# A change to a kernel

A Trainium2 kernel in raw Bass. Each change is traced through the code before it is run; then its result is given, and at the end why.

## The inputs

From the reference program:

~~~python
kernel_name = 'mk_adaln_ffn_d1_seqx_r4_6d815f'
~~~

The reference program's inputs, by name, type and shape:

~~~text
x: float32 [64, 64, 256]
cond_512: float32 [64, 128]
L0_cond_down_project: float32 [256, 64]
L0_cond_down_gamma: float32 [128, 64]
L0_cond_down_beta: float32 [128, 64]
L0_cond_up_project: float32 [64, 256]
L0_cond_up_gamma: float32 [128, 256]
L0_cond_up_beta: float32 [128, 256]
L0_ffn_attn_norm_w: float32 [256]
L0_ffn_ffn_norm_w: float32 [256]
L0_ffn_qkv_w: float32 [256, 1536]
L0_ffn_qkv_b: float32 [1536]
L0_ffn_proj_w: float32 [1024, 256]
L0_ffn_proj_b: float32 [256]
L0_ffn_attn_sink: float32 [16]
L0_ffn_gate_w: float32 [256, 32]
L0_ffn_gate_b: float32 [32]
L0_ffn_W_up: float32 [32, 256, 512]
L0_ffn_W_down: float32 [32, 256, 256]
~~~

## The kernel

This version passes the check below. Parts that the changes do not touch are left out, as marked.

~~~python
import collections
from contextlib import ExitStack
import numpy as np
import concourse.bass as bass
from concourse import mybir
from concourse.alu_op_type import AluOpType as ALU
F32, I32, U32, BF16 = mybir.dt.float32, mybir.dt.int32, mybir.dt.uint32, mybir.dt.bfloat16
F32R = mybir.dt.float32r
ACT = mybir.ActivationFunctionType
AX = mybir.AxisListType
P = 128
NSEQ, T, D = 64, 64, 256
NTOK = NSEQ * T
CH = 64
H, KV, DH = 16, 4, 64
SINK_ROWS = 3 * 2
REP = H // KV
E, TOPK, DFF = 32, 4, 256
EPS = 1e-5
KC = D // P
# ... lines 21 to 24 left out
TPM = MT // P
NT = NTOK // P
NPAIR = REP + 1
LIST = NTOK + 4 * P
LT = LIST // P
LINE = 16
ROW = D + LINE
PAIRS = NTOK * TOPK
AHEAD = 1
NET = PAIRS // P + E - 1 + (AHEAD - 1)
# ... lines 35 to 38 left out
WE = KC * 2 * DFF + FC * D
NEG = -1e30
PRODUCTS = [(0, 0), (0, 1), (1, 0)]
CHUNK_PRODUCTS = [(c, a, b) for c in range(KC) for a, b in PRODUCTS]
ORDER = [REP, 0, 1, 2, 3]
NW, NU, NPAY, NG, NY, NC = 5, 3, 3, 10, 6, 4
ROWS_AHEAD = NG - 4
NPUT, NLATE = 2, 4
NP = 4
PARTS = NT // NP
NPICK = 5
BATCH = 8
NX, XSTEP = 4, 12
ORDERS = {
    "PE": ("""
        cond down up sums pair pair pair pair pair value down score up
    """, """
        score route_turn turn_prob score route_turn route_turn attend sums value project turn_prob
        pair route_turn score pair route_pick attend pair value project route_count pair pair
        turn_prob value attend value down project turn_prob score attend up project
    """, """
        route_turn route_turn score turn_prob route_turn score attend value route_turn project
        turn_prob route_pick value attend project route_turn route_count turn_prob route_turn score
        attend project turn_prob value attend route_turn project route_pick route_turn route_pick
# ... lines 63 to 92 stand in the diff
    """, """
        split split split split pair pair split split pair split split pair pair split put put put
        put put put put put split up split put put split put put put put put put
    """, """
        split split split split split put put put put split put split put put put put put split put
        put split put put put put put put put put put put put put split split split put put put put
        put put
# ... lines 100 to 117 left out
BANKS_OF = {"cond": 1, "down": 1, "up": KC + 1, "sums": 1, "pair": 2, "value": 1,
            "turn_prob": 2, "attend": 2, "project": 1, "route_turn": 1, "route_pick": 1, "route_count": 1}
GBANKS = 4
GROUPS = len(ROOTS)
TIMES = {"cond": 1, "weights": 1, "constants": 1, "load_middle": 1, "load_late": 1, "fill_before": NM, "down": NM, "relu": NM, "up": NM, "sums": NM, "apply": NM, "pair": NM * NPAIR,
         "move": NM * NPAIR, "load_x_t": NM, "root": GROUPS, "route_pick": GROUPS, "route_count": GROUPS,
         "route_list": GROUPS, "put": NT * TOPK, "split": 3 * E, "load_third": 3 * E, "store_third": 3 * E}
ROUTE = ("root", "route_turn", "route_pick", "route_count", "route_list", "pack", "tag", "put")
LEFT = ("store_x2", "store_third")
def steps_of(engine):
    start, period, end = (part.split() for part in ORDERS[engine])
    done, steps = collections.Counter(), []
    def take(step):
        k = done[step]
        if k < TIMES.get(step, NT):
            done[step] += 1
            steps.append((step, divmod(k, NPAIR) if step in ("pair", "move") else k))
# ... lines 135 to 140 left out
    own = set(start + period + end)
# ... lines 142 to 147 left out
    banks, used = {}, 0
    for step in steps_of("PE"):
        n = BANKS_OF.get(step[0], 0)
        banks[step] = [(used + b) % GBANKS for b in range(n)]
        used += n
    return banks
class Once:
    def __init__(self, engine):
        self.engine, self.passed = engine, {}
    def wait_ge(self, sem, value):
        if value > self.passed.get(sem.name, 0):
            self.engine.wait_ge(sem, value)
            self.passed[sem.name] = value
class Own:
    def __init__(self, sem):
        self.sem, self.count = sem, 0
    def mark(self, instruction):
        instruction.then_inc(self.sem, 1)
        self.count += 1
        return self.count
def by_seq(ap):
    return ap.rearrange("p (b s) -> p b s", s=T)
def program(nc, d):
    ctx = ExitStack()
    part1 = ExitStack()
    def sb(name, shape, dt=F32, stack=ctx):
        return stack.enter_context(nc.sbuf_tensor(name, shape, dt))
    def sem(name):
        return ctx.enter_context(nc.semaphore(name))
    lists = nc.dram_tensor("lists", (E * LIST + P, ROW), F32, kind="Internal").ap()
    lists_flat = lists.rearrange("r w -> (r w)")
    pick_rows = nc.dram_tensor("pick_rows", (PAIRS, D), F32, kind="Internal").ap()
    x2_rows = nc.dram_tensor("x2_rows", (NTOK, D), F32, kind="Internal").ap()
    w_parts = nc.dram_tensor("w_parts", (E, 2, P, WE), F32, kind="Internal").ap()
    ring = sb("ring", [P, RING * 2 * WE], F32R)
    ident = sb("ident", [P, P])
# ... lines 184 to 189 left out
    begun_slot = sb("begun_slot", [1, AHEAD], I32)
    def sb1(name, shape, dt=F32):
        return sb(name, shape, dt, part1)
    w_qk = sb1("w_qk", [P, 2, KC, NPAIR * 2, P], F32R)
    w_v = sb1("w_v", [P, 2, KC, KV * DH], F32R)
    w_o = sb1("w_o", [P, H * DH // P, D])
# ... lines 196 to 203 stand in the diff
    sink_left = sb1("sink_left", [P, 3, H])
    sink_part = sb1("sink_part", [P, 3])
    mask = sb1("mask", [P, 2, 8, T], BF16)
    w_down_ones = sb1("w_down_ones", [P, KC, P])
    w_up = sb1("w_up", [P, 2, D], F32R)
    ones_r = sb1("ones_r", [P, P], F32R)
# ... lines 210 to 234 left out
    v_s = [sb1(f"v_s{i}", [P, KV * DH]) for i in range(2)]
    prob = [sb1(f"prob{i}", [P, 16, T]) for i in range(2)]
    prob_t = fourth[:, 4 * MT:4 * MT + KV * REP * T].rearrange("p (g n) -> p g n", g=KV)
    stat = [sb1(f"stat{i}", [P, 5, 16]) for i in range(2)]
    beside = [sb1(f"beside{i}", [P, 2, 16, 2]) for i in range(2)]
    x2 = [sb1(f"x2_{i}", [P, TPM, D]) for i in range(2)]
# ... lines 241 to 243 left out
    sq_scrap = sb1("sq_scrap", [P, D], BF16)
# ... lines 245 to 258 left out
        space.rearrange("p (k n) -> p k n", n=ROW)
        for space in [q_space[:, k * SIZE:(k + 1) * SIZE] for k in range(NLATE - 1)] + [rot_space[:, 0:SIZE]]]
    start = prob[1][:, :, :].rearrange("p a k -> p (a k)")
    g_up, g_down, cond_t = start[:, 0:2 * D], start[:, 2 * D:2 * D + P], start[:, 640:640 + NSEQ]
    start_w = q_r[1][:, :, :, :].rearrange("p g a n -> p (g a n)")
    qk_size, v_size = KC * NPAIR * 2 * P, KC * KV * DH
# ... lines 265 to 270 stand in the diff
              for whole, parts, size in ((whole_qk, parts_qk, qk_size), (whole_v, parts_v, v_size))
              for c in range(KC)]
    part1.close()
    plan_space = x_t[:, :, :].rearrange("p c n -> p (c n)")
    tiles_f = [plan_space[:, i * E:(i + 1) * E] for i in range(2)]
    tiles_n = plan_space[:, 2 * E:3 * E]
# ... lines 277 to 281 left out
    first = sb("picks0", [P, NP, TOPK, D])
# ... lines 283 to 296 left out
    resid = sb("resid", [P, NT, D])
    rows_out = [sb(f"rows_out{i}", [P, D]) for i in range(NY)]
    picks = [first] + [sb(f"picks{i}", [P, NP, TOPK, D]) for i in range(1, NPICK)]
    x_rows = [picks[1][:, c, :, :] for c in range(NC)]
    gbank = [ctx.enter_context(nc.psum_tensor(f"gbank{i}", [P, 512], F32)) for i in range(GBANKS)]
    scores = ctx.enter_context(nc.psum_tensor("scores", [P, 4, 512], F32))
    front = [scores[:, 0, :], scores[:, 1, :], gbank[0][:, :], gbank[1][:, :]]
    back = [gbank[2][:, :], scores[:, 2, :], scores[:, 3, :], gbank[3][:, :]]
    plan_row = gbank[2][0:1, 0:2 * P]
    list_row = gbank[3][0:1, 0:2 * P]
    overlap_rows = scores[:, 2, 0:2 * P]
    s_vector = sem("s_vector")
    s_early, s_middle, s_late, s_fill, s_before = (sem(f"s_{n}") for n in ("early", "middle", "late", "fill", "before"))
    s_packed, s_tagged, s_plan_list = (sem(f"s_{n}") for n in ("packed", "tagged", "plan_list"))
    s_x_t = sem("s_x_t")
    s_rot = [sem(f"s_rot{i}") for i in range(3)]
    s_x2_row = [sem(f"s_x2_row{i}") for i in range(2 * TPM)]
    s_x_rows = [sem(f"s_x_rows{i}") for i in range(NC)]
    s_whole, s_lower_out = ([sem(f"{n}{i}") for i in range(NW)] for n in ("s_whole", "s_lower_out"))
    s_upper_out = [sem(f"s_upper_out{i}") for i in range(NU)]
    s_listed = [sem(f"s_listed{i}") for i in range(NPUT + NLATE)]
    s_rows_in = [sem(f"s_rows_in{i}") for i in range(NG)]
    s_put = [sem(f"s_put{i}") for i in range(NY)]
    s_weight = [sem(f"s_weight{i}") for i in range(RING)]
    s_wready, s_used, s_back, s_resid, s_out = (sem(f"s_{n}") for n in ("wready", "used", "back", "resid", "out"))
    s_picks = [sem(f"s_picks{i}") for i in range(NPICK)]
    (s_cond, s_down, s_up, s_ssq1, s_qk, s_v, s_scores, s_pt, s_pv, s_proj, s_x2_turn, s_gate,
     s_count) = (sem(f"s_{n}") for n in (
         "cond", "down", "up", "ssq1", "qk", "v", "scores", "pt", "pv", "proj", "x2_turn", "gate",
         "count"))
    s_plan_row, s_in_turn, s_ug, s_mid_turn = (
        sem(f"s_{n}") for n in ("plan_row", "in_turn", "ug", "mid_turn"))
    (s_c_in, s_d_mul, s_d_sum, s_u_mul, s_u_add, s_x0, s_scaled, s_w_split, s_consts_b, s_normed, s_h, s_q_mul,
     s_v_s, s_shift, s_norm, s_x2, s_glog, s_gsub, s_picked, s_filled, s_slot_i) = (
         sem(f"s_{n}") for n in (
             "c_in", "d_mul", "d_sum", "u_mul", "u_add", "x0", "scaled", "w_split", "consts_b", "normed", "h",
             "q_mul", "v_s", "shift", "norm", "x2", "glog", "gsub", "picked", "filled",
             "slot_i"))
# ... lines 335 to 341 stand in the diff
         "act", "sq", "w_upper", "log1", "rms1", "h_upper", "exp", "sinkexp", "prob_t", "y", "ssq2", "log2", "rms2", "x2_t", "gexp",
         "upper"))
    s_in_upper, s_silu, s_rows_out = (sem(f"s_{n}") for n in ("in_upper", "silu", "rows_out"))
    s_memset, s_u_sum, s_q_add, s_lower = (sem(f"s_{n}") for n in ("memset", "u_sum", "q_add", "lower"))
    ONES = 1
    early = [
        (cond_t[:, :], d["cond_t"]), (g_down[:, 0:CH], d["g_down"]), (g_down[:, CH:P], d["b_down"]),
        (g_up[:, 0:D], d["g_up"]), (g_up[:, D:2 * D], d["b_up"]),
        (w_down_ones[:, :, 0:CH], d["w_down"].rearrange("(c p) n -> p c n", p=P)),
        (whole_up, d["w_up"]),
    ]
    middle = [
        (norm1_w[:, :], d["norm1_w"]),
# ... lines 355 to 366 stand in the diff
        (tile_no[:, :], d["tile_no"]), (begun_slot[:, :], d["begun_slot"]),
    ]
    EARLY, MIDDLE, LATE = 16 * len(early), 16 * len(middle), 16 * len(late)
    FILL, BEFORE = 16 * (AHEAD + 1), 16 * E
    LAST = NT - 1
    put_at = [t % NPUT if t < NT - 2 * TPM else (NPUT + k if k < NLATE else (k - NLATE if k < NLATE + NPUT else k - NLATE))
# ... lines 373 to 377 left out
    def sync_program(e):
# ... lines 379 to 384 left out
        def store_x2(t):
            w.wait_ge(s_x2, t + 1)
            e.dma_start(x2_rows[t * P:(t + 1) * P, :], x2[t // TPM % 2][:, t % TPM, :]).then_inc(s_x2_row[t % (2 * TPM)], 16)
        def load_third(q):
            n, k = divmod(q, 3)
# ... lines 390 to 397 left out
        def store_third(q):
            n, k = divmod(q, 3)
# ... lines 400 to 419 left out
        def load_middle():
            for dst, src in middle[1::2]:
                e.dma_start(dst, src).then_inc(s_middle, 16)
# ... lines 423 to 463 left out
        w.wait_ge(s_proj, NT)
# ... lines 465 to 469 left out
        for k in range(2 * TPM):
            w.wait_ge(s_x2_row[(LAST - k) % (2 * TPM)], 16 * ((LAST - k) // (2 * TPM) + 1))
# ... lines 472 to 479 left out
        rows = e.value_load(all_out[0:1, 0:1], min_val=NY + 1, max_val=NET + NY)
        e.wait_ge(s_rows_out, rows)
# ... lines 482 to 493 left out
    def gpsimd_program(e):
# ... lines 495 to 506 left out
        def up(m):
            for c in range(KC):
# ... lines 509 to 511 left out
                e.tensor_tensor(t_mul[:, :], t_mul[:, :], t_add[:, :], ALU.add).then_inc(s_u_sum, 1)
            w.wait_ge(s_x_t, 16 * (m + 1))
            if m >= 2:
                w.wait_ge(s_proj, TPM * (m - 1))
            for c in range(KC):
                w.wait_ge(s_u_sum, KC * m + c + 1)
                e.tensor_tensor(x0_t[m % 2][:, c, :], tmp[1][2 * c][:, :], x_t[:, c, :], ALU.add).then_inc(s_x0, 1)
        def pair(m, nth):
# ... lines 520 to 534 left out
            e.tensor_tensor(out[1], by_seq(t[2][:, :]), by_seq(t[3][:, :]), ALU.add).then_inc(s_q_add, 1)
        def put(n):
# ... lines 537 to 540 left out
            w.wait_ge(s_packed, t + 1)
# ... lines 542 to 545 left out
        def split(q):
            upper, lower = w_upper[q % NU], w_third[q % NW]
            w.wait_ge(s_upper, q + 1)
            e.tensor_tensor(lower, lower.bitcast(F32), upper.bitcast(F32), ALU.subtract).then_inc(s_lower, 1)
# ... lines 550 to 566 left out
    def tensor_program(e):
# ... lines 568 to 573 left out
        def cond(banks):
# ... lines 575 to 582 left out
        def down(m, banks):
# ... lines 584 to 590 left out
        def up(m, banks):
# ... lines 592 to 597 left out
            e.matmul(take(banks[KC])[:, :], ones_r[:, :], act[:, :], start=True, stop=True).then_inc(s_up, 1)
# ... lines 599 to 608 left out
        def pair(m, nth, banks):
            j, i, done = ORDER[nth], m % 2, 4 * (NPAIR * m + nth)
            for o in range(2):
                bank = take(banks[o])
                for k, (c, x, y) in enumerate(CHUNK_PRODUCTS):
                    w.wait_ge(s_h, KC * m + c + 1)
                    w.wait_ge(s_w_split, c + 1)
                    ins = e.matmul(bank[:, :], w_qk[:, x, c, 2 * j + o, :], h_t[i][:, y, c, :],
                                   start=k == 0, stop=k == len(CHUNK_PRODUCTS) - 1)
                ins.then_inc(s_qk, 1)
                freed[banks[o]] = (s_q_mul, done + 2 + 2 * o)
# ... lines 620 to 630 stand in the diff
            m, s = divmod(t, TPM)
            i = m % 2
            w.wait_ge(s_consts_b, 1)
            if t >= 2:
                w.wait_ge(s_norm, t - 1)
            half = [slice(go * DH, (go + 1) * DH) for go in range(2)]
            out = [scores[:, 2 * (t % 2) + go, :].rearrange("p (c k) -> p c k", k=T) for go in range(2)]
            for go in range(2):
                e.matmul(out[go], mask_rows[:, :], mask[:, go, :, :], start=True, stop=False, skip_group_check=True)
# ... lines 640 to 642 left out
            for c in range(8):
                gp, a, b = c // 4, c // 2 % 2, c % 2
                at = slice((2 * s + b) * T, (2 * s + b + 1) * T)
                for go in range(2):
                    for h in range(2):
                        q_at = slice(2 * at.start + h * T, 2 * at.start + (h + 1) * T)
                        ins = e.matmul(out[go][h * T:(h + 1) * T, c, :], q_r[i][half[go], gp, a, q_at],
                                       k_r[i][half[go], gp, at], start=False, stop=c == 7, skip_group_check=True)
            ins.then_inc(s_scores, 1)
        def turn_prob(t, banks):
            pr = prob[t % 2]
            w.wait_ge(s_norm, t + 1)
            w.wait_ge(s_middle, MIDDLE)
            w.wait_ge(s_late, LATE)
            for hb in range(2):
                bank = take(banks[hb])
                for n in range(4):
                    at = hb * 4 + n
                    ins = e.transpose(bank[:, n * P:(n + 1) * P],
                                      pr[:, 2 * at:2 * at + 2, :].rearrange("p a k -> p (a k)"), ident[:, :])
                ins.then_inc(s_pt, 1)
                freed[banks[hb]] = (s_prob_t, 2 * t + hb + 1)
        def attend(t, banks):
            w.wait_ge(s_prob_t, 2 * t + 2)
            w.wait_ge(s_v_s, t + 1)
            out = [take(banks[b]) for b in range(2)]
            for gp in range(2):
                for b in range(2):
                    keys = slice(b * T, (b + 1) * T)
                    for go in range(2):
                        g = 2 * gp + go
                        ins = e.matmul(out[b][go * DH:(go + 1) * DH, gp * 256:(gp + 1) * 256],
                                       v_s[t % 2][keys, g * DH:(g + 1) * DH], prob_t[keys, 2 * go + gp, :], start=True, stop=True)
            ins.then_inc(s_pv, 1)
            for b in range(2):
                freed[banks[b]] = (s_y, 2 * t + b + 1)
        def project(t, banks):
            m, s = divmod(t, TPM)
            bank = take(banks[0])
            w.wait_ge(s_x0, KC * m + KC)
# ... lines 683 to 688 stand in the diff
                               start=False, stop=n == 2 * REP - 1, skip_group_check=True)
            ins.then_inc(s_proj, 1)
            freed[banks[0]] = (s_x2, t + 1)
        def route_turn(t, banks):
            m, s = divmod(t, TPM)
            w.wait_ge(s_x2, t + 1)
            bank = take(banks[0])
            for c in range(KC):
                ins = e.transpose(bank[:, c * P:(c + 1) * P], x2[m % 2][:, s, c * P:(c + 1) * P], ident[:, :])
            ins.then_inc(s_x2_turn, 1)
            freed[banks[0]] = (s_x2_t, t + 1)
        def route_pick(r, banks):
# ... lines 701 to 711 left out
        def route_count(r, banks):
# ... lines 713 to 716 left out
            e.matmul(bank[:, 0:n * E], earlier[:, :], picked[:, 0:n, :].rearrange("p s n -> p (s n)"), start=True,
                     stop=False, skip_group_check=True)
            for s in range(n):
                ins = e.matmul(bank[:, (s + 1) * E:(n + 1) * E].rearrange("p (s n) -> p s n", n=E), ones_b[:, :],
                               picked[:, s:s + 1, :].to_broadcast([P, n - s, E]), start=False, stop=s == n - 1,
                               skip_group_check=True)
            ins.then_inc(s_count, 1)
            freed[banks[0]] = (s_filled, r + 1)
        for name, k in steps_of("PE"):
            banks = banks_for.get((name, k))
            if name == "cond":
                cond(banks)
            elif name == "down":
                down(k, banks)
            elif name == "up":
                up(k, banks)
# ... lines 733 to 752 left out
        w.wait_ge(s_x2, NT)
# ... lines 754 to 768 left out
        _, at = nc.values_load_multi_w_load_instructions(
            begun_slot[0:1, 0:AHEAD], engines=[mybir.EngineType.PE], min_val=0, max_val=(RING - 1) * 2 * WE,
            skip_runtime_bounds_check_because="the table holds ring offsets")
# ... lines 772 to 821 left out
        w.wait_ge(s_v_s, NT)
# ... lines 823 to 858 left out
    def scalar_program(e):
# ... lines 860 to 863 left out
        for dst, src in middle[0::2]:
            e.dma_start(dst, src).then_inc(s_middle, 16)
        def cond():
            w.wait_ge(s_early, EARLY)
            e.activation(w_up[:, 0, :], whole_up, ACT.Copy).then_inc(s_up_upper, 1)
        def down(m):
# ... lines 870 to 873 left out
        def up(m):
# ... lines 875 to 878 left out
        def weights():
            for n, (whole, parts, at) in enumerate(chunks):
                w.wait_ge(s_scaled, n + 1)
                e.activation(parts[:, 0, at], whole[:, at], ACT.Copy).then_inc(s_w_upper, 1)
        def root2(r):
            m, lo, hi = ROOTS[r]
            w.wait_ge(s_ssq2, TPM * m + hi)
            e.activation(ssq[m % 2][:, lo:hi], ssq[m % 2][:, lo:hi], ACT.Ln, bias=eps[:, 0:1], scale=1.0 / D).then_inc(
# ... lines 887 to 898 left out
            e.activation(entry[pb][:, at, 0], pair_no[:, at], ACT.Identity, bias=pair_begin[:, r:r + 1])
            e.activation(entry[pb][:, at, 2].rearrange("p (s k) -> p s k", k=TOPK),
                         rms2[m % 2][:, lo:hi].unsqueeze(2).to_broadcast([P, hi - lo, TOPK]), ACT.Copy).then_inc(s_entry, 1)
        def norm1_sums(m, banks):
            bank = gbank[banks[0]]
            w.wait_ge(s_ssq1, m + 1)
            w.wait_ge(s_memset, ONES)
            e.activation(bank[:, :], bank[:, :], ACT.Ln, bias=eps[:, 0:1], scale=1.0 / D).then_inc(s_log1, 1)
            w.wait_ge(s_log1, m + 1)
            e.activation(bank[:, :], bank[:, :], ACT.Exp, scale=-0.5).then_inc(s_rms1, 1)
        def norm1_apply(m):
            for c in range(KC):
                w.wait_ge(s_normed, KC * m + c + 1)
                if m >= 2:
                    w.wait_ge(s_v, TPM * (m - 1))
                e.activation(h_t[m % 2][:, 0, c, :], tmp[0][c][:, :], ACT.Copy).then_inc(s_h_upper, 1)
        def softmax_a(t):
# ... lines 916 to 918 left out
            e.activation(st[:, 0, :], two[:, 0, :, 0], ACT.Relu).then_inc(s_top, 1)
            w.wait_ge(s_top, t + 1)
            e.activation(two[:, 1, :, 1], st[:, 0, :], ACT.Exp, scale=-1.0).then_inc(s_sinkexp, 1)
        def turn_prob(t, banks):
            for hb in range(2):
                w.wait_ge(s_pt, 2 * t + hb + 1)
                if t:
                    w.wait_ge(s_pv, t)
                e.activation(prob_t[:, 2 * hb:2 * hb + 2, :], gbank[banks[hb]][:, :].rearrange("p (g n) -> p g n", g=2),
                             ACT.Copy).then_inc(s_prob_t, 1)
        def attend(t, banks):
            w.wait_ge(s_pv, t + 1)
            if t:
                w.wait_ge(s_proj, t)
# ... lines 933 to 940 stand in the diff
            if m >= 2:
                w.wait_ge(s_rms2, m - 1)
            e.activation(sq_scrap[:, :], x2[m % 2][:, s, :], ACT.Square, accum_out=ssq[m % 2][:, s:s + 1]).then_inc(s_ssq2, 1)
        def route_turn(t, banks):
            at = slice(t % TPM * P, (t % TPM + 1) * P)
            w.wait_ge(s_x2_turn, t + 1)
            if ROOT_OF[t]:
                w.wait_ge(s_gate, ROOT_OF[t])
            e.activation(x2_t[:, :, at], gbank[banks[0]][:, 0:D].rearrange("p (c n) -> p c n", c=KC), ACT.Copy).then_inc(
                s_x2_t, 1)
        def route_pick(r):
# ... lines 952 to 963 left out
        def pack(t):
            m, s = divmod(t, TPM)
            w.wait_ge(s_x2, t + 1)
            put_rows_free(t)
            e.activation(put_rows[put_at[t]][:, :, 0:D], x2[m % 2][:, s, :].unsqueeze(1).to_broadcast([P, TOPK, D]),
                         ACT.Copy).then_inc(s_packed, 1)
        def tag(t):
# ... lines 971 to 973 left out
            w.wait_ge(s_entry, r + 1)
            e.activation(put_rows[put_at[t]][:, :, D:D + 4], entry[r % NPAY][:, s * TOPK:(s + 1) * TOPK, :],
                         ACT.Copy).then_inc(s_tagged, 1)
        def split(q):
# ... lines 978 to 981 left out
            e.activation(w_upper[q % NU], w_third[q % NW].bitcast(F32), ACT.Copy).then_inc(s_upper, 1)
        for name, k in steps_of("ACT"):
            banks = banks_for.get((name, k))
            if name == "cond":
                cond()
            elif name == "down":
                down(k)
            elif name == "up":
                up(k)
            elif name == "weights":
                weights()
            elif name == "sums":
                norm1_sums(k, banks)
            elif name == "apply":
                norm1_apply(k)
            elif name == "softmax_a":
                softmax_a(k)
            elif name == "turn_prob":
                turn_prob(k, banks)
# ... lines 1001 to 1007 stand in the diff
                route_turn(k, banks)
            elif name == "route_pick":
                route_pick(k)
            elif name == "pack":
                pack(k)
            elif name == "tag":
                tag(k)
            elif name == "split":
                split(k)
# ... lines 1017 to 1023 left out
        def turn_in(i):
            w.wait_ge(s_in_turn, i + 1)
            for c in range(KC):
                if c == 1 and i - 5 >= NY:
                    w.wait_ge(s_put[(i - 5) % NY], 16 * ((i - 5) // NY))
                ins = e.activation(in_parts[i % IN_BUFS][0][:, c, :], front[i % FRONTS][:, c * P:(c + 1) * P], ACT.Copy,
                                   scale=norm2_w[:, c:c + 1])
            ins.then_inc(s_in_upper, 1)
        def expert_up(i):
            w.wait_ge(s_ug, i + 1)
            e.activation(silu[i % 2][:, :], front[i % FRONTS][:, DFF:2 * DFF], ACT.Silu,
                         scale=rows_in[i % NG][:, D + 2:D + 3]).then_inc(s_silu, 1)
        def expert_down(i):
# ... lines 1037 to 1039 left out
            e.activation(rows_out[i % NY][:, :], back[i % BACKS][:, D:2 * D], ACT.Copy,
                         scale=rows_in[i % NG][:, D + 1:D + 2]).then_inc(s_rows_out, 1)
# ... lines 1042 to 1046 left out
        def load_rows(i):
            if i >= NG:
                w.wait_ge(s_rows_out, i - NG + 1)
            if i < AHEAD:
                rows = lists[i * LIST + P:i * LIST + 2 * P, :]
            else:
                rows = lists_flat[bass.ds(row_at[i // BATCH][i % BATCH], P * ROW)].rearrange("(p w) -> p w", w=ROW)
            e.dma_start(rows_in[i % NG][:, :], rows).then_inc(s_rows_in[i % NG], 16)
# ... lines 1055 to 1083 left out
        for c in range(PARTS):
            t = c * NP + NP - 1
            w.wait_ge(s_sum, c + 1)
            e.activation(resid[:, t, :], gbank[c % 2][:, 0:D], ACT.Copy).then_inc(s_summed, 1)
            w.wait_ge(s_summed, c + 1)
            e.dma_start(d["out"][t * P:(t + 1) * P, :], resid[:, t, :]).then_inc(s_out, 16)
    def vector_program(e):
        w, own = Once(e), Own(s_vector)
        def cond(banks):
# ... lines 1093 to 1097 left out
            e.tensor_copy(ones_r[:, :], ones[:, :])
            w.wait_ge(s_up_upper, 1)
            e.tensor_tensor(w_up[:, 1, :], whole_up, w_up[:, 0, :].bitcast(F32), ALU.subtract).then_inc(s_up_split, 1)
        def down(m, banks):
            bank = gbank[banks[0]]
# ... lines 1103 to 1108 left out
            e.tensor_tensor(by_seq(bank[0:CH, :]), by_seq(bank[0:CH, :]),
                            c_down[0:CH, seqs].unsqueeze(2).to_broadcast([CH, MS, T]), ALU.mult)
            e.tensor_tensor(by_seq(d_add[0:CH, :]), by_seq(bank[CH:P, :]),
                            c_down[CH:P, seqs].unsqueeze(2).to_broadcast([CH, MS, T]), ALU.mult).then_inc(s_d_mul, 1)
            w.wait_ge(s_d_mul, m + 1)
            e.tensor_tensor(d_sum[0:CH, :], bank[0:CH, :], d_add[0:CH, :], ALU.add).then_inc(s_d_sum, 1)
        def relu(m):
# ... lines 1116 to 1120 left out
            e.scalar_tensor_tensor(out=act[CH:P, :], in0=d_sum[0:CH, :], scalar=0.0, in1=act[0:CH, :].bitcast(F32),
                                   op0=ALU.max, op1=ALU.subtract).then_inc(s_act, 1)
        def up(m, banks):
# ... lines 1124 to 1127 left out
            for c in range(KC):
                t_mul, t_add = tmp[1][2 * c], tmp[1][2 * c + 1]
                w.wait_ge(s_up, (KC + 1) * m + c + 1)
                e.tensor_tensor(by_seq(t_mul[:, :]), by_seq(gbank[banks[c]][:, :]),
                                c_up[:, c, seqs].unsqueeze(2).to_broadcast([P, MS, T]), ALU.mult).then_inc(s_u_mul, 1)
                w.wait_ge(s_up, (KC + 1) * (m + 1))
                e.tensor_tensor(by_seq(t_add[:, :]), by_seq(gbank[banks[KC]][:, :]),
                                c_up[:, KC + c, seqs].unsqueeze(2).to_broadcast([P, MS, T]), ALU.mult).then_inc(s_u_add, 1)
        def weights():
            w.wait_ge(s_middle, MIDDLE)
            for n, (whole, parts, at) in enumerate(chunks):
                e.tensor_scalar(whole[:, at], whole[:, at], norm1_w[:, n % KC:n % KC + 1], None, ALU.mult).then_inc(s_scaled, 1)
            for n, (whole, parts, at) in enumerate(chunks):
# ... lines 1141 to 1148 stand in the diff
            e.tensor_copy(earlier[:, :], earlier_f[:, :])
            e.tensor_copy(mask_rows[:, :], mask_rows_f[:, :])
            e.tensor_copy(mask[0:T, :, :, :].rearrange("p g c k -> p (g c) k"),
                          causal_f[0:T, :].unsqueeze(1).to_broadcast([T, H, T]))
            at = slice(T, T + SINK_ROWS)
            part = own.mark(e.tensor_scalar(sink_b[at, 0, :], sink_rows[at, :], -1.0, None, ALU.mult))
            w.wait_ge(s_vector, part)
            left = own.mark(e.scalar_tensor_tensor(out=sink_left[at, 0, :], in0=sink_rows[at, :], scalar=-1.0,
                                                   in1=sink_b[at, 0, :], op0=ALU.mult, op1=ALU.subtract))
            w.wait_ge(s_vector, left)
            part = own.mark(e.tensor_copy(sink_b[at, 1, :], sink_left[at, 0, :]))
            w.wait_ge(s_vector, part)
            left = own.mark(e.tensor_tensor(sink_left[at, 1, :], sink_left[at, 0, :], sink_b[at, 1, :], ALU.subtract))
            w.wait_ge(s_vector, left)
            got = own.mark(e.tensor_scalar(sink_left[at, 2, :], sink_left[at, 1, :], sink_part[at, 2:3], None, ALU.mult))
            for k in range(2):
                w.wait_ge(s_vector, got)
                got = own.mark(e.scalar_tensor_tensor(out=sink_left[at, 2, :], in0=sink_b[at, k, :], scalar=sink_part[at, k:k + 1],
                                                      in1=sink_left[at, 2, :], op0=ALU.mult, op1=ALU.add))
# ... lines 1168 to 1170 left out
        def norm1_apply(m, banks):
            w.wait_ge(s_rms1, m + 1)
            for c in range(KC):
                e.tensor_tensor(tmp[0][c][:, :], x0_t[m % 2][:, c, :], gbank[banks[0]][:, :], ALU.mult).then_inc(s_normed, 1)
            for c in range(KC):
                w.wait_ge(s_h_upper, KC * m + c + 1)
                w.wait_ge(s_normed, KC * m + c + 1)
                e.tensor_tensor(h_t[m % 2][:, 1, c, :], tmp[0][c][:, :], h_t[m % 2][:, 0, c, :].bitcast(F32),
                                ALU.subtract).then_inc(s_h, 1)
        def pair(m, nth, banks):
# ... lines 1181 to 1183 left out
                w.wait_ge(s_q_add, NPAIR * m + nth - 1)
            else:
                w.wait_ge(s_h, KC * m + KC)
            for n, o, sine in ((0, 0, 0), (2, 0, 1), (1, 1, 1), (3, 1, 0)):
                w.wait_ge(s_qk, 2 * (NPAIR * m + nth) + o + 1)
                e.scalar_tensor_tensor(
# ... lines 1190 to 1200 stand in the diff
            w.wait_ge(s_scores, t + 1)
            rowmax = own.mark(e.tensor_reduce(two[:, 0, :, 0], score_view(t), axis=AX.X, op=ALU.max))
            w.wait_ge(s_vector, rowmax)
            e.scalar_tensor_tensor(out=score_view(t), in0=two[:, 0, :, 0].unsqueeze(2).to_broadcast([P, 16, T]), scalar=0.0,
                                   in1=score_view(t), op0=ALU.max, op1=ALU.subtract).then_inc(s_shift, 1)
        def softmax_b(t):
            st, pr, two = stat[t % 2], prob[t % 2], beside[t % 2]
            w.wait_ge(s_exp, t + 1)
            sums = own.mark(e.tensor_reduce(two[:, 1, :, 0], score_view(t), axis=AX.X, op=ALU.add))
            w.wait_ge(s_sinkexp, t + 1)
            w.wait_ge(s_vector, sums)
            sumexp = own.mark(e.tensor_reduce(st[:, 3, :], two[:, 1, :, :], axis=AX.X, op=ALU.add))
            w.wait_ge(s_vector, sumexp)
            inverse = own.mark(e.reciprocal(st[:, 4, :], st[:, 3, :]))
            w.wait_ge(s_vector, inverse)
            if t >= 2:
                w.wait_ge(s_pt, 2 * t - 2)
            else:
# ... lines 1219 to 1232 stand in the diff
            w.wait_ge(s_gate, r + 1)
            w.wait_ge(s_rms2, r + 1)
            if n > 2:
                scaled = own.mark(e.tensor_tensor(glog[:, 0:n, :], gbank[banks[0]][:, 0:n * E].rearrange("p (s n) -> p s n", n=E),
                                                  rms2[m % 2][:, lo:hi].unsqueeze(2).to_broadcast([P, n, E]), ALU.mult))
                w.wait_ge(s_vector, scaled)
                e.tensor_tensor(glog[:, 0:n, :], glog[:, 0:n, :], b_gate[:, :].unsqueeze(1).to_broadcast([P, n, E]),
                                ALU.add).then_inc(s_glog, 1)
            else:
                for s in range(n):
                    ins = e.scalar_tensor_tensor(
                        out=glog[:, s, :], in0=gbank[banks[0]][:, s * E:(s + 1) * E],
                        scalar=rms2[m % 2][:, lo + s:lo + s + 1], in1=b_gate[:, :], op0=ALU.mult, op1=ALU.add)
# ... lines 1246 to 1252 left out
            e.tensor_tensor(gexp[:, 0:n, :], top[:, 0:n, 0:TOPK], top[:, 0:n, 0:1].to_broadcast([P, n, TOPK]),
                            ALU.subtract).then_inc(s_gsub, 1)
# ... lines 1255 to 1262 left out
            with nc.allow_low_precision("sums of 0 and 1"):
                e.tensor_reduce(picked[:, 0:n, :], onehot[:, 0:n * TOPK, :].rearrange("p (s k) n -> p s n k", k=TOPK),
                                axis=AX.X, op=ALU.add).then_inc(s_picked, 1)
        ranked = {}
        def route_count(r, banks):
            bank, n = gbank[banks[0]], ROOTS[r][2] - ROOTS[r][1]
# ... lines 1269 to 1271 left out
            ranked[r] = own.mark(e.tensor_tensor(
                rank[:, 0:n, :], bank[:, 0:n * E].rearrange("p (s n) -> p s n", n=E),
                filled[:, :].unsqueeze(1).to_broadcast([P, n, E]), ALU.add))
            w.wait_ge(s_vector, ranked[r])
            e.tensor_tensor(filled[:, :], filled[:, :], bank[:, n * E:(n + 1) * E], ALU.add).then_inc(s_filled, 1)
        def route_list(r):
# ... lines 1278 to 1280 left out
            sums = own.mark(e.tensor_reduce(gsum[:, 0, 0:n], gexp[:, 0:n, :], axis=AX.X, op=ALU.add))
            w.wait_ge(s_vector, sums)
# ... lines 1283 to 1289 left out
            e.tensor_tensor(entry[pb][:, at, 1].rearrange("p (s k) -> p s k", k=TOPK), gexp[:, 0:n, :],
                            gsum[:, 1, 0:n].unsqueeze(2).to_broadcast([P, n, TOPK]), ALU.mult)
            w.wait_ge(s_vector, ranked[r])
            slots = own.mark(e.tensor_tensor(
                onehot[:, at, :].rearrange("p (s k) n -> p s k n", k=TOPK),
                onehot[:, at, :].rearrange("p (s k) n -> p s k n", k=TOPK),
                rank[:, 0:n, :].unsqueeze(2).to_broadcast([P, n, TOPK, E]), ALU.mult))
            w.wait_ge(s_vector, slots)
            slots = own.mark(e.tensor_reduce(slot_f[:, at], onehot[:, at, :], axis=AX.X, op=ALU.add))
            w.wait_ge(s_vector, slots)
            e.tensor_copy(slot_i[pb][:, at], slot_f[:, at]).then_inc(s_slot_i, 1)
        for name, k in steps_of("DVE"):
            banks = banks_for.get((name, k))
            if name == "cond":
                cond(banks)
            elif name == "down":
                down(k, banks)
            elif name == "relu":
                relu(k)
            elif name == "up":
                up(k, banks)
            elif name == "weights":
                weights()
            elif name == "constants":
                constants()
            elif name == "apply":
# ... lines 1316 to 1329 stand in the diff
                route_count(k, banks)
            elif name == "route_list":
                route_list(k)
        w.wait_ge(s_filled, GROUPS)
        got = own.mark(e.tensor_tensor(tiles_f[0][:, :], filled[:, :], list_base[:, :], ALU.subtract))
        e.tensor_tensor(step_to[:, 0:E - 1], filled[:, 1:E], filled[:, 0:E - 1], ALU.subtract)
        stepped = own.mark(e.tensor_scalar(step_to[:, E - 1:E], filled[:, E - 1:E], -1.0, float(E * LIST + P), ALU.mult, ALU.add))
        w.wait_ge(s_vector, got)
        got = own.mark(e.tensor_scalar(tiles_i[:, :], tiles_f[0][:, :], float(P - 1), None, ALU.add))
# ... lines 1339 to 1344 left out
        e.scalar_tensor_tensor(out=tiles_n[:, :], in0=expert_no[:, :], scalar=float(AHEAD - 1), in1=tiles_i[:, :],
                               op0=ALU.is_equal, op1=ALU.add)
        got = own.mark(e.tensor_copy(tiles_f[0][:, :], tiles_i[:, :]))
        steps_up = 0
        while 1 << steps_up < E:
# ... lines 1350 to 1353 left out
            got = own.mark(e.tensor_tensor(b[:, by:E], a[:, by:E], a[:, 0:E - by], ALU.add))
# ... lines 1355 to 1362 left out
        products = own.mark(e.tensor_tensor(
            ended_n[:, :, :], ended[:, :, :], tiles_n[:, :].unsqueeze(1).to_broadcast([P, 2, E]), ALU.mult))
        steps_to = own.mark(e.tensor_tensor(
            ended_to[:, :, :], ended[:, :, :], step_to[:, :].unsqueeze(1).to_broadcast([P, 2, E]), ALU.mult))
        of_expert = own.mark(e.tensor_reduce(of_tile[:, 0, :], ended[:, :, :], axis=AX.X, op=ALU.add))
        w.wait_ge(s_vector, products)
        got = own.mark(e.tensor_reduce(of_tile[:, 1, :], ended_n[:, :, :], axis=AX.X, op=ALU.add))
        w.wait_ge(s_vector, steps_to)
        last_row = own.mark(e.tensor_reduce(of_tile[:, 4, :], ended_to[:, :, :], axis=AX.X, op=ALU.add))
        w.wait_ge(s_vector, got)
        got = own.mark(e.tensor_tensor(of_tile[:, 1, :], tile_no[:, 0:2], of_tile[:, 1, :], ALU.subtract))
# ... lines 1374 to 1396 left out
        e.tensor_scalar(plan_slot[:, :], plan_f[:, :], float(2 * WE), None, ALU.mult).then_inc(s_plan, 1)
        e.tensor_scalar(plan_wait[:, :], plan_row, 1.0, None, ALU.add).then_inc(s_plan, 1)
        e.tensor_scalar(plan_list[:, :], list_row, float(ROW), None, ALU.mult).then_inc(s_plan_list, 1)
        e.tensor_scalar(all_out[:, :], ends[0:1, E - 1:E], float(AHEAD + NY), None, ALU.add)
        e.tensor_scalar(ring_wait[:, :], ends[0:1, :], float(AHEAD + 1), None, ALU.add).then_inc(s_ring_wait, 1)
# ... lines 1402 to 1415 left out
        def expert_mid(i):
            w.wait_ge(s_silu, i + 1)
            e.scalar_tensor_tensor(out=mid[i % MID_BUFS][:, :], in0=front[i % FRONTS][:, 0:DFF],
                                   scalar=rows_in[i % NG][:, D + 2:D + 3],
                                   in1=silu[i % 2][:, :], op0=ALU.mult, op1=ALU.mult).then_inc(s_mid, 1)
        def turn_mid(i):
# ... lines 1422 to 1426 left out
            e.tensor_tensor(lower[:, :, :], turned, upper[:, :, :].bitcast(F32), ALU.subtract).then_inc(s_mid_parts, 1)
        def residual(c):
            w.wait_ge(s_back, 16)
            w.wait_ge(s_x_rows[c % NC], 16 * (c // NC + 1))
            e.tensor_tensor(resid[:, c * NX:(c + 1) * NX, :], resid[:, c * NX:(c + 1) * NX, :], x_rows[c % NC],
                            ALU.add).then_inc(s_resid, 1)
# ... lines 1433 to 1445 left out
        for c in range(PARTS):
# ... lines 1447 to 1454 left out
            e.tensor_tensor(resid[:, at, :], resid[:, at, :], pk[:, 0:NP - 1, 0, :], ALU.add).then_inc(s_final, 1)
# ... lines 1456 to 1503 left out
def kernel(**inputs):
# ... lines 1505 to 1516 left out
    rows = np.concatenate([(REP * (2 * gp + go) + j) * DH + np.arange(DH)
# ... lines 1518 to 1547 left out
~~~

## The check

Each version is built for the chip and then run in the instruction-level simulator with its race detector on. The run must end, and the outputs must be finite and agree with the reference within bounds. A version can fail by a data race, a semaphore race, a deadlock, NaN or inf, wrong values, a read of memory that it has not written, or a refusal by the build. The simulator fills memory that was never written with NaN and refuses most reads of bytes that still belong to an earlier tile.

## Change 1, to the kernel above

~~~diff
--- before.py
+++ after.py
@@ -63,30 +63,29 @@
         route_count route_pick route_count route_count
     """),
     "DVE": ("""
-        cond down relu up weights apply pair pair pair pair pair value constants down relu softmax_a
-        up softmax_b
+        cond down relu up weights apply pair pair pair pair pair constants down relu softmax_a up
+        softmax_b
     """, """
-        softmax_a softmax_a softmax_b apply value project softmax_b pair pair route_pick pair
-        softmax_a value project route_count pair pair value route_list softmax_b value down project
-        relu softmax_a up softmax_b project
+        softmax_a softmax_a softmax_b apply softmax_b pair pair route_pick pair softmax_a
+        route_count pair pair route_list softmax_b down relu softmax_a up softmax_b
     """, """
-        softmax_a softmax_a value softmax_b project softmax_b value route_pick project route_count
-        route_list softmax_a softmax_b project value project route_pick route_count route_list
-        route_pick route_count route_list route_pick route_count route_list
+        softmax_a softmax_a softmax_b softmax_b route_pick route_count route_list softmax_a
+        softmax_b route_pick route_count route_list route_pick route_count route_list route_pick
+        route_count route_list
     """),
     "ACT": ("""
-        cond down up weights sums apply down softmax_a up
+        cond down up weights sums apply value down softmax_a up
     """, """
-        turn_prob route_turn split route_turn softmax_a attend route_turn sums apply softmax_a
-        turn_prob split project split root split route_turn pack split pack attend split split split
-        turn_prob softmax_a route_pick split attend split tag tag down turn_prob attend softmax_a
-        split project pack project split tag pack tag project up
+        turn_prob route_turn split route_turn softmax_a attend route_turn project sums apply
+        softmax_a value turn_prob split split root split route_turn pack split pack attend split
+        project split split value turn_prob softmax_a route_pick split attend split project tag tag
+        down value turn_prob attend softmax_a project split pack split tag pack tag up value
     """, """
-        route_turn route_turn turn_prob pack pack route_turn attend softmax_a pack split route_turn
-        root softmax_a split turn_prob split attend split route_turn route_pick split project
-        turn_prob tag attend tag softmax_a split project pack route_turn root split split project
-        tag turn_prob tag attend project root split route_turn pack route_pick root pack route_turn
-        split tag route_pick pack split tag route_pick pack tag tag split
+        route_turn route_turn turn_prob pack pack route_turn attend softmax_a project pack split
+        route_turn root softmax_a split value turn_prob split attend split project route_turn
+        route_pick split value turn_prob tag attend tag project softmax_a split pack route_turn root
+        split split tag value turn_prob tag attend root project split route_turn pack route_pick
+        root pack route_turn split tag route_pick pack split tag route_pick pack tag tag split
     """),
     "POOL": ("""
         up pair pair pair pair pair up
@@ -196,8 +195,8 @@
     w_gate = sb1("w_gate", [P, KC, E])
     norm1_w = sb1("norm1_w", [P, KC])
     b_qk = sb1("b_qk", [P, NPAIR * 2])
-    b_v = sb1("b_v", [P, KV * DH])
-    b_o = sb1("b_o", [P, D])
+    b_v = sb1("b_v", [P, KV * DH], F32R)
+    b_o = sb1("b_o", [P, D], F32R)
     b_gate = sb1("b_gate", [P, E])
     sink_rows = sb1("sink_rows", [P, H])
     sink_b = sb1("sink_b", [P, 2, H], BF16)
@@ -265,6 +264,9 @@
     whole_qk, whole_v = start_w[:, 0:qk_size], start_w[:, qk_size:qk_size + v_size]
     whole_up = start_w[:, qk_size + v_size:qk_size + v_size + D]
     earlier_f, causal_f, mask_rows_f = start[:, 704:704 + P], start[:, 832:832 + T], start[:, 896:896 + P]
+    v_rows, o_rows = b_v[:, :], b_o[:, :]
+    whole_b = [start_w[:, at:at + D] for at in (qk_size + v_size + D, qk_size + v_size + 2 * D)]
+    bias_parts = [start_w[:, i * D:(i + 1) * D] for i in range(3)]
     parts_qk = w_qk[:, :, :, :, :].rearrange("p h c b n -> p h (c b n)")
     parts_v = w_v[:, :, :, :].rearrange("p h c n -> p h (c n)")
     chunks = [(whole, parts, slice(c * (size // KC), (c + 1) * (size // KC)))
@@ -335,7 +337,7 @@
     (s_expert, s_ring_wait, s_plan, s_in_lower, s_mid, s_mid_parts, s_final) = (
         sem(f"s_{n}") for n in ("expert", "ring_wait", "plan", "in_lower", "mid", "mid_parts", "final"))
     s_sum, s_summed = sem("s_sum"), sem("s_summed")
-    s_entry, s_top = sem("s_entry"), sem("s_top")
+    s_entry, s_top, s_bias = sem("s_entry"), sem("s_top"), sem("s_bias")
     s_act_upper, s_up_upper, s_up_split = sem("s_act_upper"), sem("s_up_upper"), sem("s_up_split")
     (s_act, s_sq, s_w_upper, s_log1, s_rms1, s_h_upper, s_exp, s_sinkexp, s_prob_t, s_y, s_ssq2, s_log2, s_rms2, s_x2_t, s_gexp,
      s_upper) = (sem(f"s_{n}") for n in (
@@ -355,12 +357,12 @@
         (whole_qk.rearrange("p (c n) -> p c n", c=KC), d["w_qk"].rearrange("(c p) n -> p c n", p=P)),
         (b_qk[:, :], d["b_qk"]), (rope[:, :, :], d["rope"]),
         (whole_v.rearrange("p (c n) -> p c n", c=KC), d["w_v"].rearrange("(c p) n -> p c n", p=P)),
-        (b_v[:, :], d["b_v"]), (ident[:, :], d["ident"]),
+        (whole_b[0], d["b_v"]), (ident[:, :], d["ident"]),
     ]
     late = [
         (causal_f[0:T, :], d["causal"]), (mask_rows_f[:, :], d["mask_rows"]),
         (sink_rows[T:T + SINK_ROWS, :], d["sink"]), (sink_part[T:T + SINK_ROWS, :], d["sink_part"]),
-        (w_o[:, :, :], d["w_o"].rearrange("(c p) n -> p c n", p=P)), (b_o[:, :], d["b_o"]),
+        (w_o[:, :, :], d["w_o"].rearrange("(c p) n -> p c n", p=P)), (whole_b[1], d["b_o"]),
         (norm2_w[:, :], d["norm2_w"]), (w_gate[:, :, :], d["w_gate"].rearrange("(c p) n -> p c n", p=P)),
         (b_gate[:, :], d["b_gate"]), (earlier_f[:, :], d["earlier"]), (expert_no[:, :], d["expert_no"]),
         (list_base[:, :], d["list_begin"]), (filled[:, :], d["list_base"]), (pair_no[:, :], d["pair_no"]), (pair_begin[:, :], d["pair_begin"]),
@@ -620,11 +622,13 @@
         def value(t, banks):
             m, s = divmod(t, TPM)
             bank = take(banks[0])
+            w.wait_ge(s_bias, 1)
+            e.matmul(bank[:, 0:KV * DH], ones_r[:, :], v_rows, start=True, stop=False)
             for k, (c, x, y) in enumerate(CHUNK_PRODUCTS):
                 w.wait_ge(s_h, KC * m + c + 1)
                 w.wait_ge(s_w_split, KC + c + 1)
                 ins = e.matmul(bank[:, 0:KV * DH], h_t[m % 2][:, x, c, s * P:(s + 1) * P], w_v[:, y, c, :],
-                               start=k == 0, stop=k == len(CHUNK_PRODUCTS) - 1)
+                               start=False, stop=k == len(CHUNK_PRODUCTS) - 1)
             ins.then_inc(s_v, 1)
             freed[banks[0]] = (s_v_s, t + 1)
         def score(t):
@@ -683,6 +687,8 @@
             for c in range(KC):
                 e.matmul(bank[:, c * P:(c + 1) * P], x0_t[m % 2][:, c, s * P:(s + 1) * P], ident[:, :], is_transpose=True,
                          start=c == 0, stop=False, skip_group_check=True)
+            w.wait_ge(s_bias, 2)
+            e.matmul(bank[:, 0:D], ones_r[:, :], o_rows, start=False, stop=False, skip_group_check=True)
             w.wait_ge(s_y, 2 * t + 2)
             for n in range(2 * REP):
                 ins = e.matmul(bank[:, 0:D], y_t[:, n // REP, n % REP, :, :].rearrange("p b s -> p (b s)"), w_o[:, n, :],
@@ -933,8 +939,19 @@
             for b in range(2):
                 e.activation(y_t[:, :, :, b, :].rearrange("p g j s -> p (g j) s"),
                              gbank[banks[b]][:, :].rearrange("p (c s) -> p c s", s=T), ACT.Copy).then_inc(s_y, 1)
-        def project(t):
+        def value(t, banks):
+            w.wait_ge(s_v, t + 1)
+            if t >= 2:
+                w.wait_ge(s_pv, t - 1)
+            e.activation(v_s[t % 2][:, :], gbank[banks[0]][:, 0:KV * DH], ACT.Copy).then_inc(s_v_s, 1)
+        def project(t, banks):
             m, s = divmod(t, TPM)
+            w.wait_ge(s_proj, t + 1)
+            if m >= 2:
+                w.wait_ge(s_x2_row[t % (2 * TPM)], 16 * (t // (2 * TPM)))
+                w.wait_ge(s_x2_turn, t - 2 * TPM + 1)
+                w.wait_ge(s_packed, t - 2 * TPM + 1)
+            e.activation(x2[m % 2][:, s, :], gbank[banks[0]][:, 0:D], ACT.Copy).then_inc(s_x2, 1)
             w.wait_ge(s_x2, t + 1)
             if t:
                 w.wait_ge(s_ssq2, t)
@@ -1001,7 +1018,9 @@
             elif name == "attend":
                 attend(k, banks)
             elif name == "project":
-                project(k)
+                project(k, banks)
+            elif name == "value":
+                value(k, banks)
             elif name == "root":
                 root2(k)
             elif name == "route_turn":
@@ -1141,8 +1160,30 @@
                 w.wait_ge(s_w_upper, n + 1)
                 e.tensor_tensor(parts[:, 1, at], whole[:, at], parts[:, 0, at].bitcast(F32), ALU.subtract).then_inc(
                     s_w_split, 1)
+            w.wait_ge(s_w_split, len(chunks))
+            bias_rows(whole_b[0], v_rows)
+        def bias_rows(bias, rows):
+            first, second, left = bias_parts
+            part = own.mark(e.tensor_copy(first.bitcast(F32R), bias))
+            w.wait_ge(s_vector, part)
+            part = own.mark(e.tensor_tensor(left, bias, first, ALU.subtract))
+            w.wait_ge(s_vector, part)
+            part = own.mark(e.tensor_copy(second.bitcast(F32R), left))
+            w.wait_ge(s_vector, part)
+            part = own.mark(e.tensor_tensor(left.bitcast(F32R), left, second, ALU.subtract))
+            w.wait_ge(s_vector, part)
+            part = own.mark(e.tensor_scalar(first, first, ident[:, 0:1], None, ALU.mult))
+            w.wait_ge(s_vector, part)
+            part = own.mark(e.scalar_tensor_tensor(out=second, in0=second, scalar=ident[:, 1:2], in1=first, op0=ALU.mult,
+                                                   op1=ALU.add))
+            w.wait_ge(s_vector, part)
+            e.scalar_tensor_tensor(out=rows, in0=left, scalar=ident[:, 2:3], in1=second, op0=ALU.mult,
+                                   op1=ALU.add).then_inc(s_bias, 1)
         def constants():
             w.wait_ge(s_late, LATE)
+            w.wait_ge(s_middle, MIDDLE)
+            w.wait_ge(s_bias, 1)
+            bias_rows(whole_b[1], o_rows)
             w.wait_ge(s_memset, ONES)
             for c in range(KC):
                 e.tensor_scalar(w_gate[:, c, :], w_gate[:, c, :], norm2_w[:, c:c + 1], None, ALU.mult)
@@ -1190,11 +1231,6 @@
                     out=by_seq(t[n][:, :]), in0=by_seq(gbank[banks[o]][:, :]), scalar=b_qk[:, 2 * j + o:2 * j + o + 1],
                     in1=rope[:, trig + sine:trig + sine + 1, :].to_broadcast([P, MS, T]), op0=ALU.add,
                     op1=ALU.mult).then_inc(s_q_mul, 1)
-        def value(t, banks):
-            w.wait_ge(s_v, t + 1)
-            if t >= 2:
-                w.wait_ge(s_pv, t - 1)
-            e.tensor_tensor(v_s[t % 2][:, :], gbank[banks[0]][:, 0:KV * DH], b_v[:, :], ALU.add).then_inc(s_v_s, 1)
         def softmax_a(t):
             st, two = stat[t % 2], beside[t % 2]
             w.wait_ge(s_memset, ONES)
@@ -1219,14 +1255,6 @@
                 w.wait_ge(s_consts_b, 1)
             e.tensor_tensor(pr[:, :, :], score_view(t), st[:, 4, :].unsqueeze(2).to_broadcast([P, 16, T]),
                             ALU.mult).then_inc(s_norm, 1)
-        def project(t, banks):
-            m, s = divmod(t, TPM)
-            w.wait_ge(s_proj, t + 1)
-            if m >= 2:
-                w.wait_ge(s_x2_row[t % (2 * TPM)], 16 * (t // (2 * TPM)))
-                w.wait_ge(s_x2_turn, t - 2 * TPM + 1)
-                w.wait_ge(s_ssq2, t - 2 * TPM + 1)
-            e.tensor_tensor(x2[m % 2][:, s, :], gbank[banks[0]][:, 0:D], b_o[:, :], ALU.add).then_inc(s_x2, 1)
         def route_pick(r, banks):
             m, lo, hi = ROOTS[r]
             n = hi - lo
@@ -1316,14 +1344,10 @@
                 norm1_apply(k, banks_for["sums", k])
             elif name == "pair":
                 pair(*k, banks)
-            elif name == "value":
-                value(k, banks)
             elif name == "softmax_a":
                 softmax_a(k)
             elif name == "softmax_b":
                 softmax_b(k)
-            elif name == "project":
-                project(k, banks)
             elif name == "route_pick":
                 route_pick(k, banks)
             elif name == "route_count":
~~~

### Trace

1. The hunks, in order.
- ORDERS: `value` and `project` leave DVE and enter ACT. The PE order is not in the diff.
- `b_v`, `b_o`: become F32R.
- New views `v_rows`, `o_rows`; `whole_b` and `bias_parts` on `start_w` (`q_r[1]`).
- Semaphore `s_bias`.
- `middle`/`late`: the biases now load into `whole_b[0]`, `whole_b[1]`.
- PE `value`: adds a bias matmul that opens the group; the products get `start=False`.
- PE `project`: a bias matmul goes between the transposes and the y products.
- ACT: new `value` (writes `v_s`); `project` now also writes `x2`. Dispatch changes to match.
- DVE: `bias_rows` called from `weights` and `constants`; `value`, `project` and their dispatch removed.

2. Sizes. The 512-column banks and h_t give MT = 512, so TPM = 4, NT = 32 and NM = 8. `qk_size` = 2·5·2·128 = 2560 and `v_size` = 512. `whole_up` is 3072..3328, `whole_b` is 3328..3584 and 3584..3840. The `q_r` indices (gp 2, a 2, `q_at` up to 1024) give 4096 columns, so the views fit. `bias_parts` covers 0..768, inside chunk 0 of `whole_qk`.

3. Does `bias_rows` overwrite `whole_qk` while it is still read? `w.wait_ge(s_w_split, len(chunks))` waits for 4 splits, and each split waited on `s_w_upper`, so the ACT and DVE reads are finished. The second call reuses the three parts after `w.wait_ge(s_bias, 1)`, which the first call's last instruction raises. Every step inside waits on its predecessor through `s_vector`. Closed.

4. Does the write of `q_r[1]` for m = 1 come too early? It follows DVE and PE pair work of m = 1. PE reaches `project(0)`, with `w.wait_ge(s_bias, 2)`, before its first m = 1 pair, so `s_qk` for m = 1 follows the second `bias_rows`. Closed by that wait.

5. Are the bias values right? Each bias row stands replicated over 128 partitions after its load. The code makes three F32R pieces and weights them with `ident[:, 0:1]`, `[:, 1:2]`, `[:, 2:3]`; row 0 holds the first, row 1 the second, row 2 the rest, other rows zero. `ones_r` sums the rows, giving the bias in every output partition. `ident` arrives with `middle`, which is waited for. `ones_r` was written in DVE `cond`, and is read by PE `up` earlier. The final output has dtype F32R, legal for the matmul operand. Values close.

6. PSUM flags. In `value` the bias matmul has `start=True` over columns 0..256 and the products add. In `project` the transposes write all 256 columns first. The Trainium skill states that an fp32 transpose sets the written bits, unlike a 2-byte one, so the bias adds. Closed.

7. ACT `project` waits on its own `s_packed` at t - 7 for m >= 2. ACT has 4 packs per period, and the counts (8 packs in the end part, 32 in all) fit routing steps that start one period late. Before period p, 4(p-1) packs are done, and project 4p+3 needs 4(p-2)+4 = 4(p-1). That does not block.

8. Does the new ACT order agree with the unchanged PE order over the four `gbank` slots? Bank allocation is printed: `banks[step] = [(used + b) % GBANKS for b in range(n)]`, with `GBANKS = 4`, and value 1, attend 2, project 1, down 1, turn_prob 2. Each PE user records the release, for value `freed[banks[0]] = (s_v_s, t + 1)`. The body of `take` is left out; its use with `freed` is the wait before reuse.

9. Start part. Steps use 1+1+3+1+10+1+1+3 = 21 slots: value(0) is on bank 0, and up(1) on banks 2, 3, 0 needs `s_v_s` >= 1. ACT does value(0) before its down(1), so this closes.

10. First period, routing steps left aside. PE: turn_prob(0) 1,2; attend(0) 3,0; sums(1) 1; value(1) 2; project(0) 3; turn_prob(1) 0,1; pairs 2,3 and 0,1; attend(1) 2,3; pair 0,1; value(2) 2; project(1) 3; pairs 0,1 and 2,3. ACT does attend(0), project(0), sums(1), apply(1), softmax_a(2), value(1), turn_prob(1), attend(1), project(1), value(2). Each release wanted so far comes without needing a later PE step: the pair after turn_prob(1) wants value(1) and project(0), and the last pair wants value(2) and project(1). All close.

11. Next PE stretch: `turn_prob value attend value down project`. The steps are turn_prob(2) on 0,1; value(3) on 2; attend(2) on 3,0; value(4) on 1; down(2) on 2; project(2) on 3. Between value(3) and down(2) exactly 1+2+1 = 4 slots pass, so down(2) takes value(3)'s bank. Routing steps cannot alter this, since none stands between them. Down(2) therefore needs `s_v_s` >= 4, which only ACT's value(3) now raises.

12. Where is ACT's value(3)? The ACT period reads `turn_prob softmax_a route_pick split attend split project tag tag` and then `down value turn_prob attend`. Its values are value(1) after the second softmax_a, value(2) after `project split split`, value(3) after `down`, value(4) at the end. Its third project, project(2), precedes both down(2) and value(3).

13. Does project(2) on ACT wait for the PE? Its first wait is `w.wait_ge(s_proj, t + 1)`, so `s_proj` >= 3, raised by PE project(2). PE issues in program order and project(2) stands after down(2). The cycle:
- PE down(2) waits for value(3)'s release, `s_v_s` >= 4.
- ACT value(3) stands behind ACT project(2).
- ACT project(2) waits for `s_proj` >= 3.
- PE project(2) stands behind PE down(2).

14. Could another engine break it? `s_v_s` has one producer left: the DVE `value` is removed along with its dispatch. The old DVE order had both values, then `down project`, in the PE's order, so the old release came first. ACT's down(2), which needs PE down's result through DVE, also stands before value(3), a second loop through the same bank. Were `take` not to wait, the bank would be overwritten unread, but the `freed` entries have no other purpose.

15. Remaining places. The end part has project(28) before value(29) on ACT while PE does value(29) then project(28), with no down between; nothing new is found there. One added semaphore and two F32R dtypes do not grow SBUF.

16. The bias arithmetic, flags and reuse of `start_w` hold. The order cycle of steps 11 to 13 is met in the first period on every schedule, before any output is written. The forecast is a deadlock between PE and ACT, PE held at down(2) and ACT at project(2).

Verdict before the run: it deadlocks (chance of passing: 4 in 100).

### Result

The version deadlocked.

~~~text
DeadlockException: Deadlock detected!
simulate(): machine quiescent with 43 timeline(s) still parked — deadlock:
  core 0 I-10053: parked on SemWait { wait: SyncWait { sync_type: semaphore, id: 203, ant_name: Some("s_v_s"), wait_mode: sem_ge_imm, wait_value: Some(4), wait_reg: None }, receive_overhead_ns: 29 }
  core 0 I-1342: parked on SemWait { wait: SyncWait { sync_type: semaphore, id: 183, ant_name: Some("s_proj"), wait_mode: sem_ge_imm, wait_value: Some(3), wait_reg: None }, receive_overhead_ns: 8 }
[cut]
~~~

## Trying a fix

Steps 11 to 13 found it: `s_v_s` 4 is PE's down(2) waiting for value(3), `s_proj` 3 is ACT's project(2). ACT's value(4) after turn_prob(3), and value(30) after route_turn(28), repeat the slip: each PE step reuses the value's bank.

~~~diff
--- before.py
+++ after.py
@@ -79,10 +79,10 @@
         turn_prob route_turn split route_turn softmax_a attend route_turn project sums apply
         softmax_a value turn_prob split split root split route_turn pack split pack attend split
-        project split split value turn_prob softmax_a route_pick split attend split project tag tag
-        down value turn_prob attend softmax_a project split pack split tag pack tag up value
+        project split split value turn_prob softmax_a route_pick split attend split value value
+        project tag tag down turn_prob attend softmax_a project split pack split tag pack tag up
     """, """
         route_turn route_turn turn_prob pack pack route_turn attend softmax_a project pack split
-        route_turn root softmax_a split value turn_prob split attend split project route_turn
-        route_pick split value turn_prob tag attend tag project softmax_a split pack route_turn root
+        route_turn root softmax_a split value turn_prob split attend split value project route_turn
+        route_pick split turn_prob tag attend tag project softmax_a split pack route_turn root
         split split tag value turn_prob tag attend root project split route_turn pack route_pick
         root pack route_turn split tag route_pick pack split tag route_pick pack tag tag split
~~~

Value(3) and value(4) now release their banks before project(2), down(2) and turn_prob(3); value(30) does so before route_turn(28). Their waits need only PE attends whose inputs ACT has already supplied. Step counts and storage stay the same, and the last period, without down and up, also closes. The unprinted sync order of weight loads and x2 stores, now fed by ACT, could hide another cycle; numerical trouble seems less likely. Chance of passing: 84 in 100.

The patched version passed the check.

The run confirms that the patched version passes in the simulator; it was not run on a chip. It cures the order fault and keeps all of the change. Moving value(4) and value(30) was not tested alone, and each stands one project earlier than its bank needs. The forecast's "Their waits need only PE attends" is false: each also has `w.wait_ge(s_v, t + 1)`, on PE's own value. No further place to mend shows.

## Why change 1 failed

The deciding rule is that a bank is retaken only after its reader's semaphore. The printed `freed` entries name that semaphore, and the parked wait shows the rule, since the body of `take` is left out. Before the change the DVE order `value down project` drained the value's bank ahead of any wait on the later project. The Trainium skill makes ScalarE's queue strict FIFO and names unsatisfiable waits as a cause of hangs, so a chip would likely hang too (not run).

The trace in hindsight. Steps 11 to 13 decided it. In step 1 one statement is false, without consequence: `project` does not enter ACT, whose order and code had a `project` already. Step 15's "nothing new is found there" is false too. In the end part, value(30) is followed on PE by attend(29), project(29) and route_turn(28); 1+2+1 = 4 slots pass, so route_turn(28) retakes value(30)'s bank, while the failing ACT order puts value(30) behind its own route_turn(28). Steps 11 to 13 also stop short of value(4): turn_prob(3) retakes its bank, and ACT had value(4) last in the period. Step 8 and the end of step 14 rested on the left-out body of `take`; the parked wait for `s_v_s` settles that it waits. The "second loop" through ACT's down(2) in step 14 rests on left-out lines and is not shown by the message; in the patched version value(3) stands ahead of down as well. The bias doubts of steps 3 to 6 are settled in the simulator, since the patched version leaves those lines unaltered.

To carry over. When bank-draining steps move to another in-order engine, take each bank reuse on PE, in the end part as well as in the period, and check that the new engine releases the old user before it waits, directly or through another engine, for any PE step that stands at or after the reuse.
